# A change to a kernel

A Trainium2 kernel in raw Bass. Each change is traced through the code before it is run; then its result is given, and at the end why.

## The inputs

From the reference program:

~~~python
kernel_name = 'mk_gps_d1_gnn_r16_95bb1b'
~~~

The reference program's inputs, by name, type and shape:

~~~text
x: float32 [3125, 256]
src: int32 [100000]
dst: int32 [100000]
edge_attr_16: float32 [100000, 16]
L0_gnn_W_l: float32 [256, 256]
L0_gnn_b_l: float32 [256]
L0_gnn_W_r: float32 [256, 256]
L0_gnn_b_r: float32 [256]
L0_gnn_W_e: float32 [256, 16]
L0_gnn_att: float32 [4, 64]
L0_gnn_bias: float32 [256]
L0_mix_Wq: float32 [4, 256, 256]
L0_mix_Wk: float32 [4, 256, 256]
L0_mix_Wv: float32 [4, 256, 256]
L0_mix_Wo: float32 [4, 256, 256]
L0_mix_bo: float32 [4, 256]
L0_mix_ln1_g: float32 [4, 256]
L0_mix_ln1_b: float32 [4, 256]
L0_mix_W1: float32 [4, 256, 1024]
L0_mix_b1: float32 [4, 1024]
L0_mix_W2: float32 [4, 1024, 256]
L0_mix_b2: float32 [4, 256]
L0_mix_ln2_g: float32 [4, 256]
L0_mix_ln2_b: float32 [4, 256]
L0_ffn_Wr: float32 [256, 8]
L0_ffn_W1s: float32 [256, 1024]
L0_ffn_b1s: float32 [1024]
L0_ffn_W2s: float32 [1024, 256]
L0_ffn_b2s: float32 [256]
L0_ffn_W1p: float32 [8, 256, 1024]
L0_ffn_b1p: float32 [8, 1024]
L0_ffn_W2p: float32 [8, 1024, 256]
L0_ffn_b2p: float32 [8, 256]
~~~

## The kernel

This version passes the check below. Parts that the changes do not touch are left out, as marked.

~~~python
from contextlib import ExitStack
import numpy as np
import concourse.bass as bass
from concourse import mybir
F32 = mybir.dt.float32
I32 = mybir.dt.int32
U32 = mybir.dt.uint32
ALU = mybir.AluOpType
ACT = mybir.ActivationFunctionType
AX = mybir.AxisListType
N, D = 3125, 256
P = 125
ROWS = (slice(0, 112), slice(112, P))
NT = N // P
GT = 5
NG = NT // GT
GN = GT * P
KC = D // 128
HALVES = ((0, 313), (313, 312))
DEPTH = 4
EXPERTS = 8
E, ED = 100000, 16
TE = 128
NTE = -(-E // TE)
# ... lines 25 to 56 left out
FF = 1024
FC = FF // 128
# ... lines 59 to 89 left out
def norm_rows(v, s, tag, n, src, dst, mv, rstd):
    v.wait_ge(s[tag + "_rstd"], n + 1)
    for j in range(GT):
        v.tensor_scalar(dst(j), src(j), mv[:, j, 0:1], rstd[:, j:j + 1],
                        ALU.subtract, ALU.mult).then_inc(s[tag + "_out"], 1)
# ... lines 95 to 108 left out
def normalised(v, s, tag, g, src, dst, mv, rstd):
    for t in range(g * GT, (g + 1) * GT):
        v.tensor_scalar(dst(t), src(t), mv[:, t, 0:1], rstd[:, t:t + 1], ALU.subtract, ALU.mult).then_inc(s[tag + "_out"], 1)
# ... lines 112 to 117 left out
def mixer(nc, s, XS, KK, ident, w, x, xn_d, sums_d, xx_d, ln1, scale0, HT, wide, kept, next_w, next_wr, next_b1, st):
    with ExitStack() as c:
        def sb(name, shape, dt=F32):
            return c.enter_context(nc.sbuf_tensor(name, shape, dt))
        def ps(name, shape):
            return c.enter_context(nc.psum_tensor(name, shape, F32))
# ... lines 124 to 160 left out
        pT = ps("m_pT", [128, 12, 128])
        pO = (pO0[:, 0:D], pT[:, 10:12, :].rearrange("p a b -> p (a b)"))
# ... lines 163 to 181 left out
        def _(sp):
# ... lines 183 to 210 left out
            for g in range(NG):
                tiles = slice(g * GT, (g + 1) * GT)
                sp.dma_start(KE[:, tiles, :], xx_d[:, tiles, :]).then_inc(s[f"m_whole{g}"], 16)
# ... lines 214 to 283 left out
        def _(pe):
# ... lines 285 to 353 left out
            def mlp_out(l, g, base, parity):
                out_rows(l, base, parity, lambda k, j: HID[:, k, j * P:(j + 1) * P], w2, FC,
                         T2(l, g + 1) + 1 if g < NG - 1 else PER_T * (l + 1) + FILL_LN1[1] + 1,
                         lambda k: pe.wait_ge(s["m_gelu"], FC * (NG * l + g) + k + 1 + 2))
            def hidden(l, g, chunks=range(FC)):
                for f in chunks:
                    b = 2 * (f % 2)
                    pe.wait_ge(s["m_gelu"], FC * (NG * l + g) + f + 1)
# ... lines 362 to 376 left out
            with pe.Fori(0, DEPTH) as l:
# ... lines 378 to 425 left out
                for m in range(KC):
                    pe.wait_ge(s["m_o_out"], PER_O * l + m + 1)
                    pe.matmul(pO[m], CT[:, m, :], wo[:, m, :], start=True, stop=True).then_inc(s["m_o_full"], 1)
# ... lines 429 to 445 left out
            pe.wait_ge(s["m_gelu"], FC * NG * DEPTH + 2)
# ... lines 447 to 456 left out
        def _(a):
            for t in range(2 * GT, 4 * GT):
                a.activation(KK[:, t, :], XS[:, t, :], ACT.Copy, scale=scale0[:, t:t + 1]).then_inc(s["m_first_out"], 1)
            with a.Fori(0, DEPTH) as l:
# ... lines 461 to 465 left out
                def q_exp(g):
                    a.wait_ge(s["m_qless"], NG * l + g + 1)
                    a.activation(queries(g), queries(g), ACT.Exp, scale=QK_SCALE).then_inc(s["m_qexp"], 1)
                def k_exp(g):
                    a.wait_ge(s["m_ksub"], NG * l + g + 1)
                    kg = KE[:, g * GT:(g + 1) * GT, :]
                    a.activation(kg, kg, ACT.Exp, scale=QK_SCALE).then_inc(s["m_kexp"], 1)
# ... lines 473 to 503 left out
                a.activation(MO[:, 1, :], pO[1], ACT.Copy, scale=rk[:, 1:2]).then_inc(s["m_o_out"], 1)
                a.wait_ge(s["m_ff_w"], 16 * FF_DMAS * l + 16 * FF_DMAS)
                with a.Fori(0, NG) as g:
                    a.wait_ge(s["m_o_full"], PER_O * l + 10 * g + 7)
                    for f in range(FC):
                        b = 2 * (f % 2)
                        a.wait_ge(s["m_hid"], FC * (NG * l + g) + f + 1)
# ... lines 511 to 521 left out
        def _(v):
# ... lines 523 to 538 left out
            def q_less(l, g):
                v.wait_ge(s["m_kq_act"], TILES * l + NT + g * GT + GT)
                v.tensor_reduce(qmax[:, :], by_heads(queries(g)), AX.X, ALU.max).then_inc(s["m_qmax"], 1)
                v.wait_ge(s["m_qmax"], NG * l + g + 1)
                v.tensor_tensor(by_heads(queries(g)), by_heads(queries(g)), qmax[:, :].unsqueeze(2).broadcast_to([P, GT * MH, MD]),
                                ALU.subtract).then_inc(s["m_qless"], 1)
# ... lines 545 to 564 left out
            def q_sum(l, g):
                v.wait_ge(s["m_qexp"], NG * l + g + 1)
                v.tensor_reduce(qsum[:, g, :], by_heads(queries(g)), AX.X, ALU.add).then_inc(s["m_qsum"], 1)
                v.wait_ge(s["m_qsum"], NG * l + g + 1)
                v.reciprocal(qrec[:, g, :], qsum[:, g, :]).then_inc(s["m_qrec"], 1)
# ... lines 570 to 576 left out
            def added(l, g, base, parity, tiles):
                for j in tiles:
                    v.wait_ge(s["m_o_full"], PER_O * l + base + j + 1)
                    x = row(XS, g, j)
                    v.tensor_tensor(x, x, pO[(j + parity) % 2][0:P, :], ALU.add).then_inc(s["m_o_out"], 1)
            def added_with_stats(l, g, base, parity, n):
                v.wait_ge(s["m_biased"], 2 * NG * l + n + 1)
                v.sem_inc(s["m_bias_seen"], 1)
                for j in range(GT + 1):
                    if j < GT:
                        added(l, g, base, parity, (j,))
                    if j:
                        v.wait_ge(s["m_o_out"], PER_O * l + base + j + 2)
                        v.sem_inc(s["m_ln_seen"], 1)
                        v.bn_stats(st[:, j - 1, :], row(XS, g, j - 1)).then_inc(s["m_ln_stats"], 1)
# ... lines 592 to 596 left out
            for g in range(2):
# ... lines 598 to 600 left out
                for j in range(GT):
                    t = g * GT + j
                    v.tensor_scalar(KK[:, t, :], XS[:, t, :], scale0[:, t:t + 1], None, ALU.mult).then_inc(s["m_ln_out"], 1)
# ... lines 604 to 610 left out
            def layer(l, last):
                def q_out(g):
                    out_transposed(PER_T * l + FILL_Q[g], group_cols(g))
                def k_less(g):
# ... lines 615 to 618 left out
                    v.tensor_tensor(kg, kg, pO0[0:P, 256:512].unsqueeze(1).broadcast_to([P, GT, D]), ALU.subtract).then_inc(s["m_ksub"], 1)
# ... lines 620 to 631 left out
                v.tensor_reduce(kcol[:, :], pO0[:, 0:D].rearrange("p (k n) -> p k n", k=KC)[:, :, 0:P], AX.X, ALU.max).then_inc(s["m_kcol"], 1)
# ... lines 633 to 660 left out
                v.reciprocal(rk[:, :], pO0[:, 0:KC]).then_inc(s["m_rk"], 1)
# ... lines 662 to 668 left out
                v.tensor_scalar(MO[:, 0, :], pO[0], rk[:, 0:1], None, ALU.mult).then_inc(s["m_o_out"], 1)
# ... lines 670 to 730 left out
def graph_attention(nc, s, zone, XS, ident, x, xn_d, g, sums_d, scratch, ln1, ln1_of, scale0):
    key_d, dl_d, eat_d, ea_d, xl_d, wl_d, tl_d, breaks_d, any_d = (scratch[n] for n in ("key", "dl", "eat", "ea", "xl", "wl", "tl", "breaks", "any"))
    by_head = lambda a: a.rearrange("p (h d) -> p h d", h=GH)
    with ExitStack() as keep:
        def kept(name, shape, dt=F32):
            return keep.enter_context(nc.sbuf_tensor(name, shape, dt))
# ... lines 737 to 743 left out
        with ExitStack() as c:
# ... lines 745 to 755 left out
            pT = c.enter_context(nc.psum_tensor("p_pT", [128, 12, 128], F32))
            pP = c.enter_context(nc.psum_tensor("p_pP", [128, 4, 512], F32))
            def sb(name, shape, dt=F32):
                return c.enter_context(nc.sbuf_tensor(name, shape, dt))
# ... lines 760 to 801 left out
            def _(sp):
                def x_group(q):
                    for r in ROWS:
                        sp.dma_start(XS[r, q * GT:(q + 1) * GT, :], x[r, q * GT:(q + 1) * GT, :]).then_inc(s[f"p_x{q}"], 16)
# ... lines 806 to 854 left out
            def _(a):
                def x_group(q):
                    for r in ROWS:
                        a.dma_start(XS[r, q * GT:(q + 1) * GT, :], x[r, q * GT:(q + 1) * GT, :]).then_inc(s[f"p_x{q}"], 16)
# ... lines 859 to 864 left out
                def group_out(q):
# ... lines 866 to 870 left out
                    for r in ROWS:
                        a.dma_start(xn_d[r, q * GT:(q + 1) * GT, :], XS[r, q * GT:(q + 1) * GT, :]).then_inc(s["p_xn_d"], 16)
# ... lines 873 to 989 left out
            def _(v):
                chain = s["i_chain"]
                done = [0]
                def then(ins):
                    done[0] += 1
                    ins.then_inc(chain, 1)
                    v.wait_ge(chain, done[0])
# ... lines 997 to 1002 left out
                def x_stats(q):
                    v.wait_ge(s[f"p_x{q}"], 32)
                    for t in range(q * GT, (q + 1) * GT):
                        v.bn_stats(st[:, t, :], XS[:, t, :]).then_inc(s["p_ln_stats"], 1)
# ... lines 1007 to 1080 left out
                def between(w):
# ... lines 1082 to 1087 left out
                    elif w == CASTS + 2:
                        v.wait_ge(s["i_next"], 1)
                        v.wait_ge(s["i_base"], 1)
                        v.tensor_tensor(dl[:, :, :], dst_f[:, :, :], base[:, :].unsqueeze(2).broadcast_to([128, CH, TE]), ALU.subtract).then_inc(s["i_dl"], 1)
# ... lines 1092 to 1111 left out
                    elif FLAGS + 4 <= w < FLAGS + 6:
                        n = w - FLAGS - 4
                        v.wait_ge(s["i_breaks"], n + 1)
                        v.tensor_reduce(anyb[:, n, :], beside[n], AX.X, ALU.min).then_inc(s["i_any"], 1)
# ... lines 1116 to 1121 left out
        with ExitStack() as mid:
            ACC = mid.enter_context(nc.sbuf_tensor("g_acc", [WN, NW, MW], F32))
            with ExitStack() as c:
                def sb(name, shape, dt=F32):
                    return c.enter_context(nc.sbuf_tensor(name, shape, dt))
# ... lines 1127 to 1190 left out
                def _(sp):
# ... lines 1192 to 1219 left out
                    def slot(i, base, t):
# ... lines 1221 to 1251 left out
                def _(p):
                    p.iota(node[:, :], pattern=[[0, 1]], base=0, channel_multiplier=1, allow_small_or_imprecise_dtypes=True).then_inc(s["a_const"], 1)
                    p.iota(nodes[:, :], pattern=[[1, WN]], base=0, channel_multiplier=0, allow_small_or_imprecise_dtypes=True).then_inc(s["a_const"], 1)
                    def slot(i, base, t):
# ... lines 1256 to 1278 left out
                def _(pe):
                    def slot(i, base, t):
# ... lines 1281 to 1362 left out
                def _(a):
                    def slot(i, base, t):
# ... lines 1365 to 1375 left out
                        elif tau == 4:
                            a.wait_ge(s["c_less"], n)
                            a.activation(fade[:, :], fade[:, :], ACT.Exp).then_inc(s["c_fade"], 1)
# ... lines 1379 to 1389 left out
                        if tau == 2:
                            a.wait_ge(s["c_diff"], n)
                            a.activation(PC[:, 0, :], FB[:, 1, :], ACT.Exp).then_inc(s["c_p"], 1)
                    a.wait_ge(s["a_opened"], 1)
                    rounds(a, slot)
                    tail(slot)
                @block.vector
                def _(v):
# ... lines 1398 to 1413 left out
                    def slot(i, base, t):
# ... lines 1415 to 1427 left out
                        if adding:
                            q = base + (t - ADD)
                            both = v.value_load(WP[0:1, (slice(q, q + 1) if isinstance(q, int) else bass.ds(q, 1))], min_val=0, max_val=1023)
# ... lines 1431 to 1461 left out
                        elif tau == 2:
                            v.wait_ge(s["c_max"], n)
                            v.tensor_tensor(FB[:, 1, :], scores, FB[:, 0, :], ALU.subtract).then_inc(s["c_diff"], 1)
                        elif tau == 3:
                            v.wait_ge(s["c_new"], n)
                            v.tensor_tensor(fade[:, :], by_item(ST[0:1, 1 - par, 0, 0:CP])[:, :, BI], pA[0:1, 0:GH], ALU.subtract).then_inc(s["c_step"], 1)
# ... lines 1468 to 1494 left out
                        if scoring:
                            wait(v, "a_gated1", base, t + 1)
                            i0 = IG * (t % BSTEPS)
                            v.tensor_reduce(AX_[:, t // BSTEPS, :, i0:i0 + IG].rearrange("p h i -> p i h"), R[:, :, :].rearrange("p i (h d) -> p i h d", h=GH),
                                            AX.X, ALU.add).then_inc(s["a_alpha"], 1)
                        if tau == 0:
                            v.wait_ge(s["c_rows"], n)
                            for d, way in enumerate((1, -1)):
# ... lines 1503 to 1509 left out
                    rounds(v, slot)
                    tail(slot)
            with ExitStack() as c:
                def sb(name, shape, dt=F32):
                    return c.enter_context(nc.sbuf_tensor(name, shape, dt))
# ... lines 1515 to 1543 left out
                def _(sp):
                    for n in range(4):
                        at = slice(n * NW // 4, (n + 1) * NW // 4)
                        sp.dma_start(XL[:, at, :], xl_d.rearrange("(w p) d -> p w d", p=WN)[:, at, :]).then_inc(s[f"e_xl{n}"], 16)
                    for k, v1 in enumerate(ln1_of):
                        sp.dma_start(ln1[:, k, :], v1).then_inc(s["e_ln1"], 16)
                    for q in range(NG):
                        sp.dma_start(XS[:, q * GT:(q + 1) * GT, :], xn_d[:, q * GT:(q + 1) * GT, :]).then_inc(s["e_xs"], 16)
                    for n in range(4):
                        at = slice(n * QUARTER, (n + 1) * QUARTER)
# ... lines 1554 to 1586 left out
                def _(a):
# ... lines 1588 to 1591 left out
                    def exps(n):
                        at = slice(n * HALF, (n + 1) * HALF)
                        a.wait_ge(s["e_less"], n + 1)
                        a.activation(e12[:, :, at, :], e12[:, :, at, :], ACT.Exp).then_inc(s["e_exp"], 1)
                    def own_rows(q):
                        for w in range(q * QUARTER, (q + 1) * QUARTER):
                            for h in range(GH):
                                part = slice(h * GW, h * GW + HD)
# ... lines 1600 to 1609 left out
                    for n in range(4):
                        at = slice(n * QUARTER, (n + 1) * QUARTER)
# ... lines 1612 to 1614 left out
                def _(v):
                    done = [0]
                    def then(ins):
                        done[0] += 1
                        ins.then_inc(s["e_chain"], 1)
                        v.wait_ge(s["e_chain"], done[0])
# ... lines 1621 to 1623 left out
                    then(v.reciprocal(deg1[:, :], deg1[:, :]))
# ... lines 1625 to 1631 left out
                    def pair_own(n):
                        v.wait_ge(s["e_gated"], n + 1)
                        v.tensor_reduce(two(own, n), two(EO, n).rearrange("p w (h d) -> p w h d", h=GH), AX.X, ALU.add).then_inc(s["e_owned"], 1)
                    def gates(n):
                        at = slice(n * HALF, (n + 1) * HALF)
                        v.wait_ge(s["e_owned"], (n + 1) * PAIRS_H)
                        then(v.tensor_tensor(m[:, at, :], cmax[:, at, :], own[:, at, :], ALU.max))
                        v.tensor_tensor(e12[:, 0, at, :], cmax[:, at, :], m[:, at, :], ALU.subtract)
                        v.tensor_tensor(e12[:, 1, at, :], own[:, at, :], m[:, at, :], ALU.subtract).then_inc(s["e_less"], 1)
                    def weights(n):
                        at = slice(n * HALF, (n + 1) * HALF)
# ... lines 1643 to 1646 left out
                        then(v.reciprocal(den[:, at, :], den[:, at, :]))
# ... lines 1648 to 1660 left out
                    def weighed(n):
                        at = slice(n * QUARTER, (n + 1) * QUARTER)
# ... lines 1663 to 1666 left out
                    def own_added(n):
                        at = slice(n * QUARTER, (n + 1) * QUARTER)
# ... lines 1669 to 1676 left out
UN = 2 * P
UNITS = -(-NT // 2)
FIRST = 4
BS = 256
HB = BS // 2
HALF_BLOCKS = (2 * N + EXPERTS * (HB - 1)) // HB
# ... lines 1683 to 1686 left out
THRS = -(-N // BS)
TOTAL = UNITS + BLOCKS
SHARED = EXPERTS
def experts(nc, s, XS, NR, ident, w, out, nr_d, y_d, HT, wide, kept, wr, b1, st):
    with ExitStack() as c:
        def sb(name, shape, dt=F32):
            return c.enter_context(nc.sbuf_tensor(name, shape, dt))
        def ps(name, shape):
            return c.enter_context(nc.psum_tensor(name, shape, F32))
        w2 = sb("f_w2", [128, (EXPERTS + 1) * FC, D])
# ... lines 1697 to 1699 left out
        HID = sb("f_hid", [128, 2, FC, BS])
# ... lines 1701 to 1708 left out
        spot = sb("f_spot", [P, HB])
# ... lines 1710 to 1721 left out
        rw = sb("f_rw", [P, NT, EXPERTS])
        rmax = sb("f_rmax", [P, NT])
        rsum = sb("f_rsum", [P, NT])
        rrec = rmax
        top = sb("f_top", [P, NT, 8])
        topi = sb("f_topi", [P, NT, 8], U32)
# ... lines 1728 to 1730 left out
        posi = topi[:, :, 0:2].rearrange("p t k -> p k t")
# ... lines 1732 to 1737 left out
        before = room[:, :].rearrange("p (b e) -> p b e", e=EXPERTS)
# ... lines 1739 to 1745 left out
        beyond = rw
# ... lines 1747 to 1757 left out
        pO = ps("f_pO", [128, 2, 512])
        pT = ps("f_pT", [128, 2, 512])
        Y1 = w2[0:P, 0:NT, :]
        pI = pT[:, 0, 256:256 + HALF_BLOCKS]
# ... lines 1762 to 1765 left out
            if not isinstance(b, int):
                return 16 * b + (32 if h == 0 else 16)
            return 16 * sum(len(tiles_in(a)) for a in range(h, b + 1, 2))
        block = c.enter_context(nc.Block())
        def last_turned(k, j):
            return pO[:, k, j * 128:j * 128 + P] if j < GT - 1 else pT[:, 1, k * 128:k * 128 + P]
        def unit_step(u):
# ... lines 1773 to 1778 stand in the diff
            for u in range(done, FIRST):
                unit(u)
            with eng.Fori(0, PAIRS // 2) as i:
                for h in range(2):
                    blk(2 * i + h, h)
            for b in range(PAIRS, BLOCKS):
                blk(b, b % 2)
            for u in range(FIRST, UNITS):
                unit(u)
        @block.sync
        def _(sp):
            def load(slot, W1, B1):
                sp.dma_start(w1[slot][:, :, :], chunked(W1)).then_inc(w1_sem[slot], 16)
                sp.dma_start(b1[:, slot, :], B1).then_inc(w1_sem[slot], 16)
            def free(G):
                sp.wait_ge(s["f_gelu"], FC * G - FC + 4)
                sp.sem_inc(s["f_seen"], 1)
            def load_b2(b, h):
                e = sp.value_load(table[0:1, 0, (slice(b, b + 1) if isinstance(b, int) else bass.ds(b, 1))], min_val=0, max_val=EXPERTS - 1)
                sp.wait_ge(s["f_drained"], 2 * (FIRST + b))
# ... lines 1799 to 1801 left out
            sp.dma_start(w2[:, SHARED * FC:, :], chunked(w["W2s"])).then_inc(s["f_w2s"], 16)
            for e in range(EXPERTS):
                sp.dma_start(w2[:, e * FC:(e + 1) * FC, :], chunked(w["W2p"][e])).then_inc(s["f_w2p"], 16)
            sp.wait_ge(s["f_table"], 1)
            def load_w1(b, h):
                e = sp.value_load(table[0:1, 0, (slice(b, b + 1) if isinstance(b, int) else bass.ds(b, 1))], min_val=0, max_val=EXPERTS - 1)
                free(FIRST + b)
# ... lines 1809 to 1816 left out
            free(FIRST + BLOCKS)
# ... lines 1818 to 1822 left out
            for g in range(NG):
                tiles = slice(g * GT, (g + 1) * GT)
                for k, to in enumerate((NR, Y1)):
                    for r in ROWS:
                        sp.dma_start(to[r, tiles, :], back[k, r, tiles, :]).then_inc(s[f"f_mine{g}"], 16)
            rows = out.rearrange("(t p) d -> p t d", p=P)
            def store(tiles):
                for r in ROWS:
                    sp.dma_start(rows[r, tiles, :], XS[r, tiles, :]).then_inc(s["f_stored"], 16)
            for g in range(NG):
                sp.wait_ge(s["f_done"], 2 * GT * (g + 1))
                store(slice(g * GT, (g + 1) * GT - (g == NG - 1)))
            sp.wait_ge(s["f_drained"], 2 * unit_step(UNITS - 1) + 3)
            store(slice(NT - 1, NT))
            sp.wait_ge(s["f_stored"], 32 * (NG + 1))
        @block.gpsimd
        def _(p):
# ... lines 1840 to 1846 left out
            p.iota(thr[:, :, :], pattern=[[HB, 2], [BS, THRS]], base=0, channel_multiplier=0,
# ... lines 1848 to 1854 left out
            p.iota(spot[:, :], pattern=[[1, HB]], base=0, channel_multiplier=0, allow_small_or_imprecise_dtypes=True).then_inc(s["f_const"], 1)
            p.iota(tile0[:, :], pattern=[[HB, HALF_BLOCKS]], base=0, channel_multiplier=0, allow_small_or_imprecise_dtypes=True).then_inc(s["f_const"], 1)
            p.iota(mine[:, :, :], pattern=[[N, 2], [1, NT]], base=1, channel_multiplier=NT, allow_small_or_imprecise_dtypes=True).then_inc(s["f_const"], 1)
            p.iota(nobody, pattern=[[HB, HALF_BLOCKS]], base=2 * N + 1, channel_multiplier=1, allow_small_or_imprecise_dtypes=True).then_inc(s["f_const"], 1)
# ... lines 1859 to 1864 left out
            def fetch(b, h):
                p.wait_ge(s["f_xgt"], b + 1)
                for r, c in enumerate(tiles_in(b)):
                    p.indirect_dma_start(out=XG[:, h, r, :], out_offset=None, in_=rows_of,
                                         in_offset=bass.IndirectOffsetOnAxis(ap=get[:, c:c + 1], axis=0)).then_inc(s[f"f_xg{h}"], 16)
            def store(b, h):
                for r, c in enumerate(tiles_in(b)):
                    p.wait_ge(s["f_drained"], 2 * (FIRST + b) + (4 if single(b) else 3 + r))
# ... lines 1873 to 1876 left out
            for b in range(BLOCKS):
                if b + 3 < BLOCKS:
                    fetch(b + 3, 1 - b % 2)
                store(b, b % 2)
            for h in range(2):
                p.wait_ge(s[f"f_y{h}"], landed(BLOCKS - 2 + h, h))
        @block.tensor
        def _(pe):
            def logits(tiles):
                for t in tiles:
                    for k in range(KC):
                        ins = pe.matmul(pT[0:P, 0, t * EXPERTS:(t + 1) * EXPERTS], HT[:, k, t * P:(t + 1) * P], wr[:, k, :],
                                        start=(k == 0), stop=(k == KC - 1))
                return ins
            def hidden(G, slot, n, x, chunks=range(FC)):
                for f in chunks:
                    pe.wait_ge(s["f_gelu"], FC * G + f + 1)
                    for k in range(KC):
                        ins = pe.matmul(pH[:, f % 4, 0:n], w1[slot][:, k, f * 128:(f + 1) * 128], x(k),
                                        start=(k == 0), stop=(k == KC - 1))
                    ins.then_inc(s["f_hid"], 1)
            def hidden_unit(u, slot, chunks=range(FC)):
                at, n = u * UN, P * len(tiles_of(u))
                hidden(unit_step(u), slot, n, lambda k: HT[:, k, at:at + n], chunks)
            def hidden_block(b, h):
# ... lines 1902 to 1906 left out
                n = HB if single(b) else BS
                hidden(FIRST + b, h, n, lambda k: XGT[:, h, k, 0:n])
            def rows(G, hid, tiles, m, second, count=1):
                pe.wait_ge(s["f_gelu"], FC * G + FC + 4)
                for j in tiles:
                    pe.wait_ge(s["f_drained"], 2 * G + j + 1)
                    for f in range(FC):
                        ins = pe.matmul(pO[0:m, j, 0:D], HID[:, hid, f, j * m:(j + 1) * m], second(f), start=(f == 0), stop=(f == FC - 1))
                    ins.then_inc(s["f_rows"], count)
            def rows_unit(u, tiles=None):
                rows(unit_step(u), unit_step(u) % 2, tiles or range(len(tiles_of(u))), P, lambda f: w2[:, SHARED * FC + f, :])
            def rows_block(b, h):
                e8 = pe.value_load(table[0:1, 1, (slice(b, b + 1) if isinstance(b, int) else bass.ds(b, 1))],
                                   min_val=0, max_val=(EXPERTS - 1) * FC)
                rows(FIRST + b, h, range(1 if single(b) else 2), 128, lambda f: w2[:, bass.ds(e8 + f, 1), :].rearrange("p a d -> p (a d)"),
                     2 if single(b) else 1)
            def turn(b, h):
                pe.wait_ge(s["f_xgt"], b + 1)
                pe.wait_ge(s[f"f_xg{h}"], landed(b, h))
                for k in range(KC):
                    for r in range(1 if single(b) else 2):
                        ins = pe.transpose(pT[:, h, (2 * k + r) * 128:(2 * k + r + 1) * 128],
                                           XG[:, h, r, k * 128:(k + 1) * 128], ident[:, :])
# ... lines 1930 to 1965 stand in the diff
            rows_unit(2)
            pe.wait_ge(s["f_table"], 1)
            turn(0, 0)
            rows_unit(FIRST - 1)
            pe.wait_ge(s["f_w2p"], 16 * EXPERTS)
            hidden_block(0, 0)
            turn(1, 1)
# ... lines 1973 to 1985 left out
            hidden_unit(FIRST, 0)
            rows_block(BLOCKS - 1, 1)
            for u in range(FIRST + 1, UNITS):
                hidden_unit(u, 0)
                rows_unit(u - 1)
            rows_unit(UNITS - 1)
        @block.scalar
# ... lines 1993 to 2002 stand in the diff
                G = unit_step(u)
                gelus(G, 1 if u < FIRST else 0, G % 2, P * len(tiles_of(u)))
            unit(0)
# ... lines 2006 to 2014 stand in the diff
            def then(ins):
                done[0] += 1
                ins.then_inc(s["f_chain"], 1)
                v.wait_ge(s["f_chain"], done[0])
            v.sem_inc(s["f_gelu"], 4)
            v.sem_inc(s["f_drained"], 2)
            v.sem_inc(s["f_xgt"], 2)
            v.sem_inc(s["f_ln_stats"], GT)
            norm_scales(v, s, "f_ln", 0, st, mv, ve)
            norm_rows(v, s, "f_ln", 0, lambda j: row(XS, NG - 1, j), lambda j: row(NR, NG - 1, j), mv, rstd)
            of_last = HT[:, :, (NG - 1) * GN:].rearrange("p k (j q) -> p k j q", j=GT)
            v.wait_ge(s["f_t_full"], KC * GT)
# ... lines 2027 to 2048 stand in the diff
            lanes = lane[:, :].unsqueeze(1).broadcast_to([P, NT, EXPERTS])
            for n in range(2):
                ins = v.tensor_tensor(pick[:, n, :, :], lanes, spread(topf[:, :, n]), ALU.is_equal)
            then(ins)
            v.tensor_tensor(mask[:, :, :], pick[:, 0, :, :], pick[:, 1, :, :], ALU.add).then_inc(s["f_mask"], 1)
# ... lines 2054 to 2059 stand in the diff
            then(v.tensor_copy(tot[:, :, :], counted(1)))
            for e in range(EXPERTS):
                ins = v.tensor_tensor_scan(upto[:, :, e], zero[0:P, 0:NT], tot[:, :, e], 0.0, ALU.add, ALU.add)
            then(ins)
            then(v.tensor_tensor(over[:, :, :, :], upto[:, NT - 1, :].unsqueeze(1).unsqueeze(3).broadcast_to([P, 2, EXPERTS, THRS]),
                                 thr[:, :, :].unsqueeze(2).broadcast_to([P, 2, EXPERTS, THRS]), ALU.is_gt))
            then(v.tensor_reduce(nb[:, :, :], over[:, :, :, :], AX.X, ALU.add))
            v.tensor_tensor(rank[:, :, :], upto[:, :, :], tot[:, :, :], ALU.subtract)
            v.tensor_scalar(limit[:, :], nb[:, 1, :], float(BS), None, ALU.mult)
            v.tensor_tensor(odd[:, :], nb[:, 0, :], nb[:, 1, :], ALU.subtract)
# ... lines 2070 to 2072 left out
            v.tensor_tensor(base[:, :], nbi[:, :], nb[:, 1, :], ALU.subtract)
            then(v.tensor_tensor_scan(oddi[:, :], zero[0:P, 0:EXPERTS], odd[:, :], 0.0, ALU.add, ALU.add))
            v.tensor_scalar(spill[:, :], spill[:, :], 0.0, None, ALU.max)
            v.tensor_scalar(base[:, :], base[:, :], float(BS), None, ALU.mult)
            then(v.tensor_tensor(jump[:, :], oddi[:, :], odd[:, :], ALU.subtract))
# ... lines 2078 to 2080 left out
            then(v.tensor_scalar(jump[:, :], jump[:, :], float(HB), None, ALU.mult))
            v.tensor_tensor(rank[:, :, :], rank[:, :, :], base[:, :].unsqueeze(1).broadcast_to([P, NT, EXPERTS]), ALU.add)
            then(v.tensor_tensor(jump[:, :], jump[:, :], limit[:, :], ALU.subtract))
# ... lines 2084 to 2088 left out
            then(v.tensor_reduce(pos[:, :, :], pick[:, :, :, :], AX.X, ALU.add))
            then(v.tensor_copy(posi[:, :, :], pos[:, :, :]))
            then(v.tensor_scalar(posi[:, :, :], posi[:, :, :], HB - 1, None, ALU.bitwise_and))
            then(v.tensor_copy(in_tile[:, :, :], posi[:, :, :]))
            v.tensor_tensor(first[:, :, :], pos[:, :, :], in_tile[:, :, :], ALU.subtract)
            then(v.tensor_tensor(before[:, :, :], nbi[:, :].unsqueeze(1).broadcast_to([P, BLOCKS, EXPERTS]),
                                 bnum[:, :].unsqueeze(2).broadcast_to([P, BLOCKS, EXPERTS]), ALU.is_le))
            v.tensor_scalar(left[:, :], jnum[:, :], spill[:, 0:1], None, ALU.subtract)
            then(v.tensor_reduce(eb[:, 0, :], before[:, :, :], AX.X, ALU.add))
            then(v.tensor_tensor(odd_before[:, :, :], oddi[:, :].unsqueeze(1).broadcast_to([P, SINGLES, EXPERTS]),
                                 left[:, :].unsqueeze(2).broadcast_to([P, SINGLES, EXPERTS]), ALU.is_le))
            then(v.tensor_reduce(eo[:, :], odd_before[:, :, :], AX.X, ALU.add))
            v.tensor_scalar(left[:, :], left[:, :], 0.0, None, ALU.is_ge)
            then(v.tensor_tensor(eo[:, :], eo[:, :], eb[:, 0, PAIRS:BLOCKS], ALU.subtract))
            then(v.tensor_tensor(eo[:, :], eo[:, :], left[:, :], ALU.mult))
            then(v.tensor_tensor(eb[:, 0, PAIRS:BLOCKS], eb[:, 0, PAIRS:BLOCKS], eo[:, :], ALU.add))
            then(v.tensor_scalar(eb[:, 0, :], eb[:, 0, :], float(EXPERTS - 1), None, ALU.min))
            then(v.tensor_scalar(eb[:, 1, :], eb[:, 0, :], float(FC), None, ALU.mult))
            v.tensor_copy(table[:, :, :], eb[:, :, :]).then_inc(s["f_table"], 1)
            def onehots(k):
                tiles = lambda a, n: a[:, k, :].unsqueeze(2).broadcast_to([P, NT, n])
                now = at_tile[:, k, :, :]
# ... lines 2111 to 2124 stand in the diff
            onehots(1)
            v.wait_ge(s["f_drained"], 6)
            v.wait_ge(s["f_b2s"], 16)
            then(v.tensor_tensor(XS[:, :, :], XS[:, :, :], b2s[:, :].unsqueeze(1).broadcast_to([P, NT, D]), ALU.add))
            v.wait_ge(s["f_whose"], 2)
            then(v.tensor_copy(whose[:, :], pI))
            then(v.scalar_tensor_tensor(out=nobody, in0=whose[:, :], scalar=0.0, in1=nobody, op0=ALU.is_equal, op1=ALU.mult))
            then(v.tensor_tensor(nobody, nobody, whose[:, :], ALU.add))
# ... lines 2133 to 2137 left out
            def xgt(b, h):
                v.wait_ge(s["f_turned"], b + 1)
                v.wait_ge(s["f_hid"], FC * (FIRST + b - 1))
                if single(b):
                    ins = v.tensor_copy(XGT[:, h, :, 0:HB], pT[:, h, :].rearrange("p (k n) -> p k n", k=KC)[:, :, 0:HB])
                else:
                    ins = v.tensor_copy(XGT[:, h, :, :].rearrange("p k n -> p (k n)"), pT[:, h, :])
                ins.then_inc(s["f_xgt"], 1)
            def block_rows(b, h):
# ... lines 2147 to 2149 left out
                for j in range(1 if single(b) else 2):
                    v.wait_ge(s["f_rows"], 2 * (FIRST + b) + (2 if single(b) else j + 1))
                    v.tensor_tensor(Y[:, h, j, :], pO[:, j, 0:D], b2[:, h, :], ALU.add).then_inc(s["f_drained"], 2 if single(b) else 1)
            for u in range(2, FIRST - 1):
                unit_rows(u)
            xgt(0, 0)
            unit_rows(FIRST - 1)
# ... lines 2157 to 2170 left out
            def combine(g):
                v.wait_ge(s[f"f_mine{g}"], 64)
                for k, rows in enumerate((NR, Y1)):
                    for t in range(g * GT, (g + 1) * GT):
                        v.scalar_tensor_tensor(out=XS[:, t, :], in0=rows[:, t, :], scalar=gate[:, k, t:t + 1], in1=XS[:, t, :],
                                               op0=ALU.mult, op1=ALU.add).then_inc(s["f_done"], 1)
                    v.wait_ge(s["f_done"], GT * (2 * g + k + 1))
            after = {8: (0, 1), 9: (2,), 10: (3,), 11: (4,)}
            for u in range(FIRST, UNITS):
                unit_rows(u)
                if u in after:
                    v.wait_ge(s["f_drained"], 2 * unit_step(u) + len(tiles_of(u)) + 2)
                    for g in after[u]:
                        combine(g)
def gps_layer(nc, a, out):
    with ExitStack() as c:
        zone = c.enter_context(nc.sbuf_tensor("XS", [128, NT * D], F32))
        XS = zone[0:P, :].rearrange("p (t d) -> p t d", d=D)
# ... lines 2189 to 2196 left out
        nr_d, y_d = dram("nr_d", (P, NT, D)), dram("y_d", (2 * N + 1 + HALF_BLOCKS * HB, D))
# ... lines 2198 to 2211 left out
        graph_attention(nc, s, zone, XS, ident, a["x"], xn_d, part("gnn_"), sums_d, scratch, ln1, (a["mix_ln1_g"][0], a["mix_ln1_b"][0]), scale0)
# ... lines 2213 to 2216 left out
        wr = c.enter_context(nc.sbuf_tensor("f_wr", [128, KC, EXPERTS], F32))
        b1 = c.enter_context(nc.sbuf_tensor("f_b1", [128, 2, FC], F32))
# ... lines 2219 to 2221 left out
        mixer(nc, s, XS, normed, ident, part("mix_"), a["x"], xn_d, sums_d, xx_d, ln1, scale0, turned, wide, kept, part("ffn_"), wr, b1, stats)
        f = Names(nc)
        experts(nc, f, XS, normed, ident, part("ffn_"), out, nr_d, y_d, turned, wide, kept, wr, b1, stats)
        f.give_back(s, kept)
def laid_out(inputs):
    a = {n: np.asarray(v) for n, v in inputs.items()}
    tiles = NTE + 1
    spare = tiles * TE - E
    ea = np.pad(a["edge_attr_16"], ((0, spare), (0, 0))).reshape(tiles, TE, ED)
    src = np.pad(a["src"], (0, spare)).reshape(tiles, TE)
    dst = np.pad(a["dst"], (0, spare), constant_values=NOWHERE).reshape(tiles, TE)
    d = {"x": a["x"].reshape(NT, P, D).transpose(1, 0, 2), "gnn_src": src, "gnn_dst": dst, "gnn_dstT": dst.T, "gnn_ea": ea.reshape(tiles, -1),
         "gnn_eaT": ea.transpose(0, 2, 1).reshape(tiles, -1)}
# ... lines 2235 to 2265 left out
~~~

## The check

Each version is built for the chip and then run in the instruction-level simulator with its race detector on. The run must end, and the outputs must be finite and agree with the reference within bounds. A version can fail by a data race, a semaphore race, a deadlock, NaN or inf, wrong values, a read of memory that it has not written, or a refusal by the build. The simulator fills memory that was never written with NaN and refuses most reads of bytes that still belong to an earlier tile.

## Change 1, to the kernel above

~~~diff
--- before.py
+++ after.py
@@ -1773,6 +1773,7 @@
             return u if u < FIRST else u + BLOCKS
         def tiles_of(u):
             return range(2 * u, min(2 * u + 2, NT))
+        CHOSEN = (slice(0, (NG - 1) * GT), slice((NG - 1) * GT, NT))
         def single(b):
             return isinstance(b, int) and b >= PAIRS
         def steps(eng, unit, blk, done=0):
@@ -1930,36 +1931,48 @@
                 ins.then_inc(s["f_turned"], 1)
             pe.wait_ge(w1_sem[1], 32)
             pe.wait_ge(kept["f_small"], 16)
-            for f in range(FC // 2):
+            turns_at, done = 5, 0
+            for f in range(turns_at):
                 hidden_unit(0, 1, (f,))
-                logits(range(3 * f, 3 * f + 3))
+                logits(range(done, done + 2 - f % 2))
+                done += 2 - f % 2
             pe.wait_ge(s["f_ln_out"], GT)
             for k in range(KC):
                 for j in range(GT):
                     pe.transpose(last_turned(k, j), NR[:, GT * (NG - 1) + j, k * 128:(k + 1) * 128],
                                  ident[0:P, 0:P]).then_inc(s["f_t_full"], 1)
+            for f in range(turns_at, FC):
+                hidden_unit(0, 1, (f,))
+                logits(range(done, done + 2 - f % 2))
+                done += 2 - f % 2
+            for f in range(FC // 2):
+                hidden_unit(1, 1, (f,))
+                ins = logits(range(done, done + 2))
+                done += 2
+            ins.then_inc(s["f_logits"], 1)
+            pe.wait_ge(s["f_t_out"], KC + 1)
             for f in range(FC // 2, FC):
-                hidden_unit(0, 1, (f,))
-                logits(range(2 * f + 4, 2 * f + 6))
-            pe.wait_ge(s["f_t_out"], KC + 1)
-            logits(range((NG - 1) * GT, NT)).then_inc(s["f_logits"], 1)
-            hidden_unit(1, 1)
+                hidden_unit(1, 1, (f,))
+                now = 1 + (f == FC - 1)
+                ins = logits(range(done, done + now))
+                done += now
+            ins.then_inc(s["f_logits"], 1)
             pe.wait_ge(s["f_w2s"], 16)
-            rows_unit(0, (0,))
+            rows_unit(0)
+            hidden_unit(2, 1, (0, 1))
             pe.wait_ge(s["f_mask"], 1)
             pe.wait_ge(s["f_const"], 12)
             picked_of = mask[:, :, :].rearrange("p t e -> p (t e)")
             for n, m in enumerate((lower, ones)):
                 ins = pe.matmul(pT[0:P, 1, n * NT * EXPERTS:(n + 1) * NT * EXPERTS], m[:, :], picked_of, start=True, stop=True)
             ins.then_inc(s["f_counts"], 1)
-            rows_unit(0, (1,))
+            hidden_unit(2, 1, range(2, FC))
+            rows_unit(1)
             def whose_places(k):
                 pe.wait_ge(s["f_onehots"], 2 * k + 2)
                 for t in range(NT):
                     ins = pe.matmul(pI, at_spot[:, k, t, :], at_tile[:, k, t, :], start=(k == 0 and t == 0), stop=(k == 1 and t == NT - 1))
                 ins.then_inc(s["f_whose"], 1)
-            hidden_unit(2, 1)
-            rows_unit(1)
             hidden_unit(3, 1)
             whose_places(0)
             whose_places(1)
@@ -1993,10 +2006,10 @@
         def _(a):
             for r in ROWS:
                 a.dma_start(nr_d[r, 0:(NG - 1) * GT, :], NR[r, 0:(NG - 1) * GT, :]).then_inc(s["f_nr_d"], 16)
-            def gelus(G, slot, hid, n):
+            def gelus(G, slot, hid, n, chunks=range(FC)):
                 if not (isinstance(G, int) and G < 2):
                     a.wait_ge(s["f_rows"], 2 * G - 2)
-                for f in range(FC):
+                for f in chunks:
                     a.wait_ge(s["f_hid"], FC * G + f + 1)
                     a.activation(HID[:, hid, f, 0:n], pH[:, f % 4, 0:n], ACT.Gelu, bias=b1[:, slot, f:f + 1]).then_inc(s["f_gelu"], 1)
             def unit(u):
@@ -2006,9 +2019,11 @@
             a.wait_ge(s["f_ln_out"], GT)
             for r in ROWS:
                 a.dma_start(nr_d[r, (NG - 1) * GT:, :], NR[r, (NG - 1) * GT:, :]).then_inc(s["f_nr_d"], 16)
-            a.wait_ge(s["f_lsub"], 1)
-            a.activation(rw[:, :, :], rw[:, :, :], ACT.Exp).then_inc(s["f_rexp"], 1)
-            steps(a, unit, lambda b, h: gelus(FIRST + b, h, h, HB if single(b) else BS), 1)
+            for n, tiles in enumerate(CHOSEN):
+                gelus(1, 1, 1, UN, range(n * FC // 2, (n + 1) * FC // 2))
+                a.wait_ge(s["f_lsub"], n + 1)
+                a.activation(rw[:, tiles, :], rw[:, tiles, :], ACT.Exp).then_inc(s["f_rexp"], 1)
+            steps(a, unit, lambda b, h: gelus(FIRST + b, h, h, HB if single(b) else BS), 2)
         @block.vector
         def _(v):
             done = [0]
@@ -2027,22 +2042,41 @@
             for k in range(KC):
                 v.tensor_copy(of_last[:, k, 0:GT - 1, :], pO[:, k, :].rearrange("p (j q) -> p j q", q=128)[:, :, 0:P]).then_inc(s["f_t_out"], 1)
             v.tensor_copy(of_last[:, :, GT - 1, :], pT[:, 1, 0:KC * 128].rearrange("p (k q) -> p k q", k=KC)[:, :, 0:P]).then_inc(s["f_t_out"], 1)
+            def unit_rows(u):
+                G = unit_step(u)
+                if u == UNITS - 1:
+                    v.wait_ge(s["f_done"], 2 * NT)
+                for j, t in enumerate(tiles_of(u)):
+                    v.wait_ge(s["f_rows"], 2 * G + j + 1)
+                    v.tensor_tensor(XS[:, t, :], XS[:, t, :], pO[0:P, j, 0:D], ALU.add).then_inc(s["f_drained"], 1)
             def spread(x):
                 return x.unsqueeze(2).broadcast_to([P, NT, EXPERTS])
-            v.wait_ge(s["f_logits"], 1)
             logits = pT[0:P, 0, 0:NT * EXPERTS].rearrange("p (t e) -> p t e", t=NT)
-            then(v.tensor_reduce(rmax[:, :], logits, AX.X, ALU.max))
-            v.tensor_tensor(rw[:, :, :], logits, spread(rmax[:, :]), ALU.subtract).then_inc(s["f_lsub"], 1)
-            v.wait_ge(s["f_rexp"], 1)
-            then(v.tensor_reduce(rsum[:, :], rw[:, :, :], AX.X, ALU.add))
-            then(v.reciprocal(rrec[:, :], rsum[:, :]))
-            then(v.tensor_tensor(rw[:, :, :], rw[:, :, :], spread(rrec[:, :]), ALU.mult))
-            for t in range(NT):
-                ins = v.max(top[:, t, :], rw[:, t, :])
-            then(ins)
-            for t in range(NT):
-                ins = v.max_index(topi[:, t, :], top[:, t, :], rw[:, t, :])
-            then(ins)
+            spread_part = lambda x, at: x[:, at].unsqueeze(2).broadcast_to([P, at.stop - at.start, EXPERTS])
+            def less_max(n):
+                at = CHOSEN[n]
+                v.wait_ge(s["f_logits"], n + 1)
+                then(v.tensor_reduce(rmax[:, at], logits[:, at, :], AX.X, ALU.max))
+                v.tensor_tensor(rw[:, at, :], logits[:, at, :], spread_part(rmax, at), ALU.subtract).then_inc(s["f_lsub"], 1)
+            def shares(n):
+                at = CHOSEN[n]
+                v.wait_ge(s["f_rexp"], n + 1)
+                then(v.tensor_reduce(rsum[:, at], rw[:, at, :], AX.X, ALU.add))
+                then(v.reciprocal(rrec[:, at], rsum[:, at]))
+                then(v.tensor_tensor(rw[:, at, :], rw[:, at, :], spread_part(rrec, at), ALU.mult))
+                for t in range(at.start, at.stop):
+                    ins = v.max(top[:, t, :], rw[:, t, :])
+                then(ins)
+            def indices(n):
+                for t in range(CHOSEN[n].start, CHOSEN[n].stop):
+                    ins = v.max_index(topi[:, t, :], top[:, t, :], rw[:, t, :])
+                return ins
+            less_max(0)
+            shares(0)
+            less_max(1)
+            indices(0)
+            shares(1)
+            then(indices(1))
             v.tensor_tensor(rsum[:, :], top[:, :, 0], top[:, :, 1], ALU.add)
             then(v.tensor_copy(topf[:, :, :], topi[:, :, :]))
             v.wait_ge(s["f_const"], 12)
@@ -2054,6 +2088,7 @@
             then(v.reciprocal(rrec[:, :], rsum[:, :]))
             for n in range(2):
                 v.tensor_tensor(gate[:, n, :], top[:, :, n], rrec[:, :], ALU.mult)
+            unit_rows(0)
             v.wait_ge(s["f_counts"], 1)
             size = NT * EXPERTS
             counted = lambda n: pT[0:P, 1, n * size:(n + 1) * size].rearrange("p (t e) -> p t e", t=NT)
@@ -2111,14 +2146,6 @@
                 then(v.tensor_tensor(now, tile0[:, :].unsqueeze(1).broadcast_to([P, NT, HALF_BLOCKS]), tiles(first, HALF_BLOCKS), ALU.is_equal))
                 v.tensor_tensor(now, now, tiles(mine, HALF_BLOCKS), ALU.mult).then_inc(s["f_onehots"], 1)
                 v.tensor_tensor(at_spot[:, k, :, :], spot[:, :].unsqueeze(1).broadcast_to([P, NT, HB]), tiles(in_tile, HB), ALU.is_equal).then_inc(s["f_onehots"], 1)
-            def unit_rows(u):
-                G = unit_step(u)
-                if u == UNITS - 1:
-                    v.wait_ge(s["f_done"], 2 * NT)
-                for j, t in enumerate(tiles_of(u)):
-                    v.wait_ge(s["f_rows"], 2 * G + j + 1)
-                    v.tensor_tensor(XS[:, t, :], XS[:, t, :], pO[0:P, j, 0:D], ALU.add).then_inc(s["f_drained"], 1)
-            unit_rows(0)
             v.wait_ge(s["f_nr_d"], 64)
             onehots(0)
             unit_rows(1)
~~~

### Trace

1. The hunks in order.
- Setup: `CHOSEN` is (tiles 0..19, tiles 20..24), since NG=5, GT=5, NT=25.
- Tensor: logits are spread over units 0 and 1. `f_logits` is incremented twice, the `f_t_out` wait moves, `rows_unit(0)` is whole, and unit 2 is split around the counts. Banks touched: `pH` 0..3, `pO` 0..1, `pT` 0 and 1.
- Scalar: `gelus` takes `chunks`. Unit 1 is interleaved with two `Exp` over `rw`, using `f_lsub` and `f_rexp` at 1 and 2. `steps` starts at 2.
- Vector: the softmax and top-k are split into `less_max`, `shares` and `indices`. `unit_rows` is defined earlier, and `unit_rows(0)` sits ahead of the `f_counts` wait.

2. Tile counts. The first loop (f=0..4) does 2,1,2,1,2, so done=8. f=5..7 does 1,2,1, so 12. Unit 1 f=0..3 does 2 each, so 20. f=4..7 does 1,1,1,2, so 25. The first `f_logits` increment covers tiles 0..19 and the second covers 20..24. Every tile is written once, and both slices of `CHOSEN` match.

3. Are the transposed columns of tiles 20..24 present before tile 20? They are written by the `of_last` copies, which give `f_t_out` KC+1=3. `pe.wait_ge(s["f_t_out"], KC + 1)` stands before the last loop. Unit 1 reads tiles 2 and 3, and unit 0 reads 0 and 1, none of them in the last group. This holds.

4. `f_gelu` values. Vector adds 4 at the start, unit 0 brings 12, and unit 1 chunks 0..3 bring 16. Tensor's unit 1 chunk f waits for 8+f+1: 9 at f=0, 13 at f=4, 16 at f=7. Scalar reaches 16 before its first `a.wait_ge(s["f_lsub"], n + 1)`. So chunk 7 and the second `f_logits` can be issued without any softmax step, and `less_max(1)` is fed.

5. Can the loop of waits close on itself? Scalar waits `f_lsub` 1, which needs `f_logits` 1, given after unit 1 chunk 3. It then does chunks 4..7 (`f_hid` 13..16, given) and waits `f_lsub` 2, which needs `f_logits` 2. Tensor's `hidden_unit(2, 1, (0, 1))` waits for 17 and 18, met by chunks 4 and 5. `f_mask` needs `f_rexp` 2, which needs nothing later on Tensor. Unit 2 on Scalar waits `f_rows` 2, given by `rows_unit(0)` ahead of the mask. Chunk 4 of unit 2 waits for 21, its own first gelu. No cycle.

6. `f_drained`: `rows_unit(0)` waits 1 and 2, met by the initial 2. `rows_unit(1)` waits 3 and 4. `unit_rows(0)` supplies them before the `f_counts` wait, and its `f_rows` 1 and 2 come from before the counts matmuls. The later wait for 6 is met after `unit_rows(1)`. `pO` is free for `rows_unit(0)` because the copies out of it counted in `f_t_out`.

7. SBUF reuse. `rrec = rmax`: `shares(0)` overwrites columns 0..19 after `f_rexp` 1, which follows the completed subtraction through `f_lsub`. `less_max(1)` writes only columns 20..24 of `rmax` and `rw`. Each reduce, reciprocal, product and last `max` is chained. `indices(0)` touches `topi` 0..19, read only after `then(indices(1))`, which completes later on the same FIFO engine. `HID[:, 1]` has no earlier user among the units. The new operands are slices of old legal ones: one PSUM input, fp32, at most 125 partitions.

8. PSUM banks of the split logits. `pT` is [128, 2, 512] fp32, so `pT[:, 0, :]` is one 2 KiB bank. All 200 logits columns lie in it: tiles 0..19 are columns 0..159 and tiles 20..24 are 160..199, on partitions 0..124, all four quadrants. Does anything keep Tensor's later writes away from Vector's reads of the first part?
Vector, after its last `f_t_out` increment, executes `v.wait_ge(s["f_logits"], n + 1)` with 1, then `tensor_reduce(rmax[:, at], logits[:, at, :], ...)`, then the subtraction that also reads `logits[:, at, :]`.
Tensor, after the first `f_logits` increment, waits `f_t_out` 3, runs unit 1 chunk 4 after `f_gelu` 13, then `logits(range(20, 21))` into columns 160..167 of the same bank. After 14, 15 and 16 come tiles 21, 22, then 23 and 24.

9. Search for an edge from those Vector reads to those writes. `f_t_out` 3 is incremented before the reads in Vector's program, so it does not cover them. By step 4, `f_gelu` 13..16 come from Scalar's chunks 0..3 of unit 1, issued before the `f_lsub` wait. No `f_lsub`, `f_rexp` or `f_chain` wait stands in Tensor's loop. The first gelu that follows `f_lsub` is chunk 4, giving 17, awaited only at `hidden_unit(2, 1, (0, 1))`, after all five tiles. So the reads and the writes are unordered.

10. Do disjoint columns save it? The Trainium skill, in "PSUM — Partial Sum Buffer", says that a TensorE write beside a VectorE access in the same bank and quadrant collides even at different columns, and that guarding must be by bank and quadrant. Bytes of tiles 0..19 are not overwritten, and `start=True` clears bits rather than data, so values alone would survive. The bank access itself remains the fault. Before the change, one `f_logits` increment after all logits kept the reads behind every write.

11. The symmetric places: `less_max(1)` reads after all logits writes. Tensor's counts matmuls go to bank 1 of `pT`, whose reader is done by `f_t_out` 3. `whose_places` writes `pI` in bank 0 after `f_onehots`, far behind both subtractions. `hidden_unit` writes `pH` banks whose gelu four chunks back is complete. `unit_rows(0)` reads `pO` bank j after `f_rows` j+1, and `rows_unit(1)` waits for the drain. None of these adds a fault.

12. Weighing: counts, waits and values hold throughout, and no deadlock or uninitialised read appears. The one fault is in bank 0 of `pT`: Vector's `less_max(0)` reads against Tensor's logits for tiles 20..24, with no semaphore between them. The forecast is a race report as a PSUM bank conflict. The remaining doubt is whether the detector flags disjoint columns of one bank on this schedule.

Verdict before the run: it fails with a data race (chance of passing: 19 in 100).

### Result

The version failed with a data race.

~~~text
PsumBankConflict: PSUM bank conflict (core 0): DVE READ(f_pT) and the earlier PE WRITE(f_pT) both use PSUM bank 6, partitions 0-31, and nothing orders them: the earlier instruction is PE instruction #5773 and engine DVE is only synchronized with PE instructions through #5765.
Prior Instruction I-10497 :  PE Matmult out=[dt.float32@f_pT_set+168:[[1024, 125], [1, 8]]] in=[dt.float32@f_wr_set+8:[[16, 128], [1, 8]], dt.float32@turned_set+5750:[[6250, 128], [1, 125]]] start_tensor_calc=False stop_tensor_calc=True tile_size=(128, 128) tile_position=(0, 0) 
Current Instruction I-13030 : DVE TensorReduce wait:S[f_logits]>=1 out=[dt.float32@f_rmax_set:[[25, 125], [1, 20]]] in=[dt.float32@f_pT_set:[[1024, 125], [8, 20], [1, 8]]] op=AluOpType.max axis=AxisListType.X  update:S[f_chain]++1
~~~

## Trying a fix

Steps 8 to 10 found it: PE #5773 writes offset 168, tile 21, in bank 6, while DVE's `less_max(0)` reduce knows PE only through #5765, the first `f_logits` increment. Tensor must wait for `f_lsub` 1, which follows both reads, before tile 20.

~~~diff
--- before.py
+++ after.py
@@ -1952,4 +1952,5 @@
             ins.then_inc(s["f_logits"], 1)
             pe.wait_ge(s["f_t_out"], KC + 1)
+            pe.wait_ge(s["f_lsub"], 1)
             for f in range(FC // 2, FC):
                 hidden_unit(1, 1, (f,))
~~~

The chained reduce and the subtraction both finish before `f_lsub` reaches 1, so all five later tiles write bank 6 after them. Vector gets there with only `f_logits` 1, already given, so no cycle arises. The second `f_lsub` increment needs `f_logits` 2, behind the new wait, so its count is safe. The remaining risk is a fault in the split softmax or the moved `unit_rows(0)` that the early stop hid. Chance of passing: 88 in 100.

The patched version passed the check.

The run confirms that `pe.wait_ge(s["f_lsub"], 1)` orders the pair and that no second fault appears; the patched version was not run on a chip. The patch cures the fault. "Tensor must wait" is too strong: a separate bank would also do. The patch gives up the overlap of chunk 4's hidden matmuls with `less_max(0)`; placed after that chunk and before `logits` of tile 20, the wait would keep it.

## Why change 1 failed

The rule is in "PSUM — Partial Sum Buffer": two engines touching one bank and quadrant need an order, even at disjoint columns. Before change 1 the single `f_logits` increment came after all 25 tiles, so Vector's reads stood behind every logits write.

A chip would be exposed too (not run): the page gives `PSUM_COLLISION` and wrong data to readers when the accesses overlap.

The trace in hindsight. Steps 8 to 10 decided it. One clause of step 10 is false for a chip: "values alone would survive". Bytes that are not overwritten do not protect the read, because the page says that colliding readers mostly get wrong data, even at disjoint columns. The recount of tiles (8, 12, 20, 25), of `f_gelu` (12 after unit 0, 16 before the first `f_lsub` wait, 17 for `hidden_unit(2, 1, (0, 1))`) and of `f_drained` agrees with the code.

The result settles the doubt left in step 12: the detector does flag disjoint columns of one bank. No second fault was named, and the patched version passed. The `pH` banks in steps 1 and 11 rest on a declaration that is left out, but the forecast race does not depend on them.

To carry over. When one completion increment after a series of matmuls is split so that a reader starts on the first part, check whether the remaining matmuls write the same PSUM bank and quadrant. If they do, either an order or a separate bank or quadrant is needed, however disjoint the columns.
